# A change to a kernel

A Trainium2 kernel in Tile for eight cores. Each change is traced through the code before it is run; then its result is given, and at the end why.

## The inputs

From the reference program:

~~~python
kernel_name = 'mk_conv_attn_hybrid_d2_conv_nchw768_r4_f5f95c'
~~~

The reference program's inputs, by name, type and shape, before any split over the cores:

~~~text
x: bfloat16 [8, 192, 16, 16]
L0_conv_conv_w: bfloat16 [192, 220]
L0_conv_conv_b: bfloat16 [192]
L1_attn_wq: bfloat16 [192, 192]
L1_attn_wk: bfloat16 [192, 192]
L1_attn_wv: bfloat16 [192, 192]
L1_ffn_Wg: bfloat16 [8, 192]
L1_ffn_bg: bfloat16 [8]
L1_ffn_W1: bfloat16 [8, 469, 192]
L1_ffn_W2: bfloat16 [8, 469, 192]
L1_ffn_W3: bfloat16 [8, 192, 469]
~~~

## The kernel

This version passes the check below.

~~~python
import numpy as np
import ml_dtypes
from concourse import mybir
import concourse.bass as bass
from concourse.libnrt import PhysicalAddress, logical_to_physical_core_id
from concourse.replica_groups import get_dma_mask_from_physical
BF = mybir.dt.bfloat16
F = mybir.dt.float32
R = mybir.dt.float32r
I32 = mybir.dt.int32
U32 = mybir.dt.uint32
OP = mybir.AluOpType
AF = mybir.ActivationFunctionType
AX = mybir.AxisListType
PE = mybir.EngineType.PE
def input_shard_spec():
    a = ("core_a", "core_b", "hbm")
    return {
        "x": (a, None, None, None),
        "L1_ffn_W1": (a, None, None),
        "L1_ffn_W2": (a, None, None),
        "L1_ffn_W3": (a, None, None),
    }
def _consts():
    p = np.arange(128)
    r, wp = p >> 4, p & 15
    par = (np.arange(32) >> 4)[None, :]
    w = (np.arange(32) & 15)[None, :]
    dy = r[:, None] - 3 - par
    ok = (dy >= -3) & (dy <= 3)
    masks = [(wp[:, None] == w + s * dy) & ok for s in (1, 0, -1)]
    causal = np.where(p[None, :] <= p[:, None], 0.0, -1e30)
    upper = (p[:, None] < p[None, :]).astype(np.float64)
    iota = np.broadcast_to(np.arange(256)[None, :], (128, 256))
    cb = np.concatenate([causal, upper] + masks + [iota], axis=1)
    eall = np.zeros((28, 30, 16))
    for q in range(28):
        eall[q, q + 1, :] = 1.0
    grp = np.zeros((128, 96))
    c = np.arange(96)
    grp[:96] = (c[:, None] // 6 == c[None, :] // 6) / 6.0
    cf = np.concatenate([np.eye(128), grp], axis=1)
    bf = ml_dtypes.bfloat16
    return cb.astype(bf), np.ascontiguousarray(cf.astype(np.float32)), eall.reshape(28, 480).astype(bf)
def kernel(tc, ins, outs):
    nc = tc.nc
    x, out = ins["x"], outs[0]
    V, S, G, T = nc.vector, nc.scalar, nc.gpsimd, nc.tensor
    cbn, cfn, ean = _consts()
    cb_d = nc.inline_tensor(cbn, name="kconst_b")
    cf_d = nc.inline_tensor(cfn, name="kconst_f")
    ea_d = nc.inline_tensor(ean, name="kconst_e")
    G8 = [list(range(8))]
    ET = mybir.EngineType
    with tc.sbuf_pool(name="sb", bufs=1) as sb, tc.psum_pool(name="ps", bufs=7) as ps, tc.psum_pool(name="pw", bufs=1) as psw:
        oall = [sb.tile([128 - 64 * k, 7, 256], BF, name=f"oall{k}") for k in range(2)]
        ob = [sb.tile([128 - 64 * k, 256], BF, name=f"ob{k}") for k in range(2)]
        with tc.manual_schedule(engines={ET.PE, ET.DVE, ET.Activation, ET.Pool, ET.SP}):
            def st(shape, dt, name):
                return sb.tile(shape, dt, name=name)
            def bank(shape, dt, name):
                return ps.tile(shape, dt, tag="bank", name=name)
            W1, W2, W3 = ins["L1_ffn_W1"][0], ins["L1_ffn_W2"][0], ins["L1_ffn_W3"][0]
            xt = st([96, 2, 256], BF, "xt")
            cf = st([128, 224], F, "cf")
            cw = st([96, 2, 220], BF, "cw")
            cb = st([128, 608], BF, "cb")
            eall = st([28, 480], BF, "eall")
            wm = st([67, 2, 7, 192], BF, "wm")
            w3 = st([96, 2, 384], BF, "w3")
            w3z = st([96, 2, 128], BF, "w3z")
            wqkv = st([96, 3, 2, 192], BF, "wqkv")
            cbias = st([96, 2], BF, "cbias")
            wg = st([8, 192], BF, "wg")
            bg = st([128, 8], BF, "bg")
            def load_qkv(eng, i, n):
                eng.dma_start(out=wqkv[:, i], in_=ins[n].rearrange("(k p) e -> p k e", p=96))
            nc.sync.dma_start(out=xt[:], in_=x[0].rearrange("(k p) h w -> p k (h w)", p=96))
            nc.scalar.dma_start(out=cf[:], in_=cf_d[:, :])
            nc.sync.dma_start(out=wm[:, 0], in_=W1.rearrange("(p k) d -> p k d", p=67))
            nc.scalar.dma_start(out=wm[:, 1], in_=W2.rearrange("(p k) d -> p k d", p=67))
            nc.gpsimd.dma_start(out=wg[:], in_=ins["L1_ffn_Wg"][:, :])
            nc.sync.dma_start(out=cw[:], in_=ins["L0_conv_conv_w"].rearrange("(k p) c -> p k c", p=96))
            load_qkv(nc.sync, 1, "L1_attn_wk")
            load_qkv(nc.sync, 0, "L1_attn_wq")
            nc.gpsimd.dma_start(out=eall[:], in_=ea_d[:, :])
            nc.gpsimd.dma_start(out=cbias[:], in_=ins["L0_conv_conv_b"].rearrange("(k p) -> p k", p=96))
            load_qkv(nc.sync, 2, "L1_attn_wv")
            nc.sync.dma_start(out=cb[:], in_=cb_d[:, :])
            nc.sync.dma_start(out=w3[:], in_=W3[:, 0:384].rearrange("(k p) f -> p k f", p=96))
            V.memset(w3z[:, :, 0:43], 0.0)
            nc.sync.dma_start(out=w3z[:, :, 43:128], in_=W3[:, 384:469].rearrange("(k p) f -> p k f", p=96))
            nc.gpsimd.dma_start(out=bg[:], in_=ins["L1_ffn_bg"][:].partition_broadcast(128))
            causal, upper = cb[:, 0:128], cb[:, 128:256]
            masks = cb[:, 256:352].rearrange("p (m q) -> p m q", m=3)
            iota = cb[:, 352:608]
            identf, grp = cf[:, 0:128], cf[0:96, 128:224]
            NS = 258
            fv = st([96, 2, 22, 16], BF, "fv")
            fh = st([96, 2, 22, 16], BF, "fh")
            onesb = st([128, 256], BF, "onesb")
            mhalf = st([128, 2], F, "mhalf")
            actw = st([128, 1], F, "actw")
            one = st([128, 1], F, "one")
            zst = st([128, 3, NS], BF, "zst")
            hb = st([128, 4, NS], BF, "hb")
            mine = st([128, 1410], BF, "mine")
            mine3 = st([128, 768], BF, "mine3")
            V.memset(mhalf[:], -0.5)
            V.memset(one[:], 1.0)
            S.activation(out=actw[:], in_=one[:], func=AF.Sqrt)
            V.memset(onesb[:], 1.0)
            wbank = psw.tile([128, 512], F, name="wbank")
            def warm(n):
                for _ in range(n):
                    T.matmul(wbank[:, 0:256], lhsT=onesb[:, 0:128], rhs=onesb[:], start=True, stop=True)
            warm(14)
            for f_ in (fv, fh):
                V.memset(f_[:, :, 0:3], 0.0)
                V.memset(f_[:, :, 19:22], 0.0)
            V.memset(zst[:, :, 0:1], 0.0)
            V.memset(zst[:, :, NS - 1:NS], 0.0)
            V.memset(zst[64:128, 1], 0.0)
            V.memset(zst[0:64, 2], 0.0)
            wid = st([1, 16], I32, "wid")
            wida = st([1, 10], I32, "wida")
            sgn = st([1, 8], F, "sgn")
            V.memset(sgn[:, 0:4], 1.0)
            V.memset(sgn[:, 4:8], -1.0)
            V.memset(wida[:, 8:9], 1)
            V.memset(wida[:, 9:10], -1)
            V.memset(hb[:, :, 0:1], 0.0)
            V.memset(hb[:, :, NS - 1:NS], 0.0)
            V.memset(mine[:].rearrange("p (b c) -> p b c", b=3)[:, :, 469:470], 0.0)
            every = st([128, 8, 1410], BF, "every")
            every3 = st([128, 8, 768], BF, "every3")
            identb = st([128, 128], BF, "identb")
            identr = st([128, 128], R, "identr")
            bst = st([96, 2, 6], F, "bst")
            mv = st([96, 2, 2], F, "mv")
            gq = st([96, 2], F, "gq")
            gv = st([96, 2], F, "gv")
            gsd = st([96, 2], F, "gsd")
            nsd = st([128, 2], F, "nsd")
            grs = st([96, 2], F, "grs")
            gnb = st([96, 2], F, "gnb")
            f = st([96, 2, 256], R, "f")
            fsq = st([96, 2, 256], BF, "fsq")
            cct = st([28, 192], BF, "cct")
            cwt = st([96, 2, 192], R, "cwt")
            wgb = st([96, 2, 8], BF, "wgb")
            wgs = st([128, 8], F, "wgs")
            gx = st([96, 228], R, "gx")
            wx = st([128, 4, 2, 192], BF, "wx")
            qkt = st([96, 2, 2, 192], R, "qkt")
            qkm = st([96, 3, 2], F, "qkm")
            bt = st([96, 2, 192], R, "bt")
            wvt = st([96, 2, 192], R, "wvt")
            wvc = st([96, 2, 210], R, "wvc")
            cbf = st([96, 2], F, "cbf")
            bgf = st([128, 8], F, "bgf")
            n2 = st([128, 2], F, "n2")
            rn = st([128, 2], R, "rn")
            mt = st([128, 4, 8, 32], BF, "mt")
            sc = float(192.0 ** -0.5)
            def expand(kind):
                pwx = bank([128, 2, 192], F, "pwx")
                for par in range(2):
                    s0 = (7 * kind - par + 1) * 16
                    T.matmul(pwx[:, par], lhsT=eall[:, s0:s0 + 128], rhs=cct[:], start=True, stop=True)
                return lambda: S.copy(out=wx[:, kind], in_=pwx[:])
            def wblock(i, parts):
                pw = bank([128, 7, 68], BF, "pw")
                for k in range(7):
                    for o0, m, c0, n in parts:
                        T.transpose(out=pw[o0:o0 + n, k, 0:67], in_=wm[:, m, k, c0:c0 + n], identity=identb[:67, :67])
                return lambda eng: eng(out=mine[:, 470 * i:470 * i + 469].rearrange("p (a b) -> p b a", b=7), in_=pw[:, :, 0:67])
            def gram(g_, f_, k):
                for j in range(8):
                    T.matmul(
                        g_[:, j], lhsT=f_[:, k, 2 * j:2 * j + 8].rearrange("p a b -> p (a b)"),
                        rhs=f_[:, k, 2 * j + 3:2 * j + 5].rearrange("p a b -> p (a b)"),
                        start=(k == 0 and j == 0), stop=(k == 1), skip_group_check=True,
                    )
            def maskmul(m):
                V.tensor_tensor(
                    out=mt[:, m], in0=(gV if m < 3 else gH)[:],
                    in1=masks[:, m if m < 3 else 1].unsqueeze(1).to_broadcast([128, 8, 32]), op=OP.mult,
                )
            def contract(m):
                for par in range(2):
                    for ko in range(2):
                        if m < 3:
                            o = po[ko].rearrange("p (j a w) -> p j a w", j=8, a=2)[:, :, par]
                        else:
                            o = po[ko].rearrange("p (h j a) -> p j a h", j=8, a=2)[:, :, par]
                        T.matmul(
                            o, lhsT=wx[:, m, par, 96 * ko:96 * ko + 96],
                            rhs=mt[:, m].rearrange("p j (a w) -> p j a w", a=2)[:, :, par],
                            start=False, stop=(m == 3 and par == 1), skip_group_check=True,
                        )
            gg = gx[:, 96:132].rearrange("p (k c) -> p k c", k=2)
            V.memset(gg[:, :, 8:16].bitcast(F), 0.0)
            V.memset(gx[:, 112:114].bitcast(F), 1.0 / 256.0)
            V.memset(gx[:, 130:132].bitcast(F), 1.0 / 256.0)
            for k in range(2):
                V.bn_stats(out=bst[:, k], in_=xt[:, k])
            for k in range(2):
                V.bn_aggr(out=mv[:, k], in_=bst[:, k])
            for k in range(2):
                V.scalar_tensor_tensor(out=mv[:, k, 1:2], in0=mv[:, k, 0:1], scalar=mv[:, k, 0:1], in1=mv[:, k, 1:2], op0=OP.mult, op1=OP.add)
            G.tensor_copy(out=identr[:], in_=identf)
            G.tensor_copy(out=gx[:, 0:96], in_=identf[:96, :96])
            G.tensor_copy(out=gx[:, 132:228], in_=identf[:96, :96])
            S.copy(out=identb[:], in_=identf)
            for o_ in oall:
                G.memset(o_[:], 0.0)
            pg = bank([96, 2, 2], F, "pg")
            T.matmul(pg[:].rearrange("p a b -> p (a b)"), lhsT=grp, rhs=mv[:].rearrange("p a b -> p (a b)"), start=True, stop=True)
            pgt = wbank[0:96, 256:272].rearrange("p (k e) -> p k e", k=2)
            for k in range(2):
                T.matmul(pgt[:, k], lhsT=wg[:, 96 * k:96 * k + 96], rhs=identb[:8, :8], start=True, stop=True)
            ev0 = wblock(0, [(0, 0, 0, 128)])
            ev2 = wblock(2, [(0, 0, 128, 64), (64, 1, 128, 64)])
            pcw = bank([96, 2, 192], BF, "pcw")
            pcc = bank([28, 192], BF, "pcc")
            for ko in range(2):
                T.transpose(out=pcc[:, 96 * ko:96 * ko + 96], in_=cw[:, ko, 192:220], identity=identb[:96, :96])
            for kc in range(2):
                for ko in range(2):
                    T.transpose(out=pcw[:, kc, 96 * ko:96 * ko + 96], in_=cw[:, ko, 96 * kc:96 * kc + 96], identity=identb[:96, :96])
            S.activation(out=gq[:], in_=pg[:, :, 0], func=AF.Square)
            V.scalar_tensor_tensor(out=gv[:], in0=pg[:, :, 1], scalar=1e-5, in1=gq[:], op0=OP.add, op1=OP.subtract)
            S.activation(out=gsd[:], in_=gv[:], func=AF.Sqrt)
            ev0(S.copy)
            V.reciprocal(out=grs[:], in_=gsd[:])
            V.scalar_tensor_tensor(out=gnb[:], in0=pg[:, :, 0], scalar=-1.0, in1=grs[:], op0=OP.mult, op1=OP.mult)
            ev1 = wblock(1, [(0, 1, 0, 128)])
            pqk = [bank([96, 2, 192], BF, f"pqk{i}") for i in range(2)]
            for i in (1, 0):
                for ke in range(2):
                    for kd in range(2):
                        T.transpose(out=pqk[i][:, ke, 96 * kd:96 * kd + 96], in_=wqkv[:, i, kd, 96 * ke:96 * ke + 96], identity=identb[:96, :96])
            pqs = bank([96, 384], F, "pqs")
            def sums(i):
                for ke in range(2):
                    for kd in range(2):
                        c_ = 2 * i + ke
                        T.matmul(pqs[:, 64 * c_:64 * c_ + 64], lhsT=wqkv[:, i, kd, 96 * ke:96 * ke + 96], rhs=onesb[:96, 0:64], start=(c_ == 2 and kd == 0), stop=(kd == 1), skip_group_check=True)
            sums(1)
            S.activation(out=fsq[:, 1], in_=xt[:, 1], func=AF.Square, bias=gnb[:, 1:2], scale=grs[:, 1:2])
            V.tensor_scalar(out=f[:, 0], in0=xt[:, 0], scalar1=grs[:, 0:1], scalar2=gnb[:, 0:1], op0=OP.mult, op1=OP.add)
            V.tensor_tensor(out=fsq[:, 0], in0=f[:, 0].bitcast(F), in1=f[:, 0].bitcast(F), op=OP.mult)
            V.tensor_scalar(out=f[:, 1], in0=xt[:, 1], scalar1=grs[:, 1:2], scalar2=gnb[:, 1:2], op0=OP.mult, op1=OP.add)
            V.tensor_copy(out=cct[:], in_=pcc[:])
            V.tensor_copy(out=gg[:, :, 0:8], in_=pgt)
            V.tensor_copy(out=wgb[:], in_=gg[:, :, 0:8].bitcast(F))
            S.copy(out=cwt[:], in_=pcw[:])
            ev1(S.copy)
            pn2 = bank([128, 2], F, "pn2")
            for k in (1, 0):
                for tt in range(2):
                    T.matmul(pn2[:, tt:tt + 1], lhsT=fsq[:, k, 128 * tt:128 * tt + 128], rhs=onesb[:96, 0:1], start=(k == 1 and tt == 0), stop=(k == 0), skip_group_check=True)
            S.activation(out=nsd[:], in_=pn2[:], func=AF.Sqrt)
            V.tensor_scalar(out=n2[:], in0=nsd[:], scalar1=1e-12, scalar2=None, op0=OP.max)
            with nc.allow_low_precision(reason="f32r operand of the broadcast matmul"):
                V.reciprocal(out=rn[:], in_=n2[:])
            ev2(S.copy)
            with tc.collective(replica_groups=G8, shared_outs=[every[:]], sems=1, stream="w") as cc:
                (recv,) = cc.sems
                cc.remote_dma_broadcast_einops(every[:], mine[:], remote_sem=recv, repeat="R p f -> S p R f")
                cc.wait_inc(recv, 16, acquire=[every[:]])
            sums(0)
            sums(2)
            V.tensor_scalar(out=qkm[:].rearrange("p a b -> p (a b)"), in0=pqs[:, 0:384:64], scalar1=-1.0 / 192.0, scalar2=None, op0=OP.mult)
            for ke in range(2):
                S.activation(out=qkt[:, 1, ke], in_=pqk[1][:, ke], func=AF.Identity, bias=qkm[:, 1, ke:ke + 1])
            V.tensor_tensor(out=qkt[:, 0], in0=pqk[0][:], in1=qkm[:, 0].unsqueeze(2).to_broadcast([96, 2, 192]), op=OP.add)
            po = [bank([96, 256], F, f"po{ko}") for ko in range(2)]
            for ko in range(2):
                for k in range(2):
                    T.matmul(po[ko][:], lhsT=cwt[:, k, 96 * ko:96 * ko + 96], rhs=f[:, k], start=(k == 0), stop=False, skip_group_check=True)
            pws = wbank[:, 272:280]
            for k in range(2):
                T.matmul(pws, lhsT=onesb[0:96, 0:128], rhs=wgb[:, k], start=(k == 0), stop=(k == 1))
            pvt = bank([96, 2, 192], BF, "pvt")
            for ke in range(2):
                for kd in range(2):
                    T.transpose(out=pvt[:, ke, 96 * kd:96 * kd + 96], in_=wqkv[:, 2, kd, 96 * ke:96 * ke + 96], identity=identb[:96, :96])
            prn = bank([96, 256], F, "prn")
            for tt in range(2):
                T.matmul(prn[:, 128 * tt:128 * tt + 128], lhsT=rn[:, tt:tt + 1].to_broadcast([128, 96]), rhs=identr[:], start=(tt == 0), stop=(tt == 1), skip_group_check=True)
            for k in range(2):
                V.tensor_tensor(out=fv[:, k, 3:19, :].rearrange("p h w -> p (h w)"), in0=prn[:], in1=f[:, k].bitcast(F), op=OP.mult)
            for ko in range(2):
                T.matmul(po[ko][:], lhsT=identb[:96, :96], rhs=xt[:, ko], start=False, stop=False, skip_group_check=True)
            wc0 = expand(0)
            wc1 = expand(1)
            for k in range(2):
                S.copy(out=fh[:, k, 3:19, :], in_=fv[:, k, 3:19, :].rearrange("p h w -> p w h"))
            wc0()
            wc1()
            V.tensor_scalar(out=wgs[:], in0=pws, scalar1=-256.0 / 192.0, scalar2=None, op0=OP.mult)
            V.tensor_copy(out=bgf[:], in_=bg[:])
            V.tensor_copy(out=cbf[:], in_=cbias[:])
            gV = bank([128, 8, 32], F, "gV")
            gram(gV, fv, 0)
            gram(gV, fv, 1)
            gH = bank([128, 8, 32], F, "gH")
            gram(gH, fh, 0)
            gram(gH, fh, 1)
            wc2 = expand(2)
            wc2()
            for m in range(4):
                maskmul(m)
            wc3 = expand(3)
            wc3()
            contract(0)
            contract(1)
            contract(2)
            contract(3)
            for ke in range(2):
                S.activation(out=wvt[:, ke], in_=pvt[:, ke], func=AF.Identity, bias=qkm[:, 2, ke:ke + 1])
            pb = bank([96, 2, 192], F, "pb")
            for kd in range(2):
                for ke in range(2):
                    T.matmul(pb[:, kd], lhsT=qkt[:, 1, ke, 96 * kd:96 * kd + 96], rhs=qkt[:, 0, ke], start=(ke == 0), stop=(ke == 1))
            x2r = st([96, 2, 256], R, "x2r")
            x2l = st([96, 2, 256], R, "x2l")
            x2f = st([96, 256], F, "x2f")
            xsq = st([96, 2, 256], BF, "xsq")
            V.tensor_scalar(out=x2r[:, 0], in0=po[0][:], scalar1=cbf[:, 0:1], scalar2=None, op0=OP.add)
            S.activation(out=x2r[:, 1], in_=po[1][:], func=AF.Identity, bias=cbf[:, 1:2])
            S.activation(out=bt[:], in_=pb[:], func=AF.Copy, scale=sc)
            S.activation(out=xsq[:, 1], in_=x2r[:, 1].bitcast(F), func=AF.Square)
            S.activation(out=x2f[:], in_=po[1][:], func=AF.Identity, bias=cbf[:, 1:2])
            G.tensor_tensor(out=x2l[:, 1], in0=x2f[:], in1=x2r[:, 1].bitcast(F), op=OP.subtract)
            V.tensor_tensor(out=xsq[:, 0], in0=x2r[:, 0].bitcast(F), in1=x2r[:, 0].bitcast(F), op=OP.mult)
            V.scalar_tensor_tensor(out=x2l[:, 0], in0=po[0][:], scalar=cbf[:, 0:1], in1=x2r[:, 0].bitcast(F), op0=OP.add, op1=OP.subtract)
            pxt = bank([128, 2, 228], F, "pxt")
            def tokens(src, first, ks=(0, 1)):
                for k in ks:
                    for tt in range(2):
                        T.matmul(pxt[:, tt, 96 * k:96 * k + 114], lhsT=src[:, k, 128 * tt:128 * tt + 128], rhs=gx[:, 114 * k:114 * k + 114], start=(first and k == 0 and tt == 0), stop=not first, skip_group_check=True)
            pvx = bank([96, 2, 210], F, "pvx")
            for ke in range(2):
                for kd in range(2):
                    T.matmul(pvx[:, kd, 96 * ke:96 * ke + 114], lhsT=wvt[:, ke, 96 * kd:96 * kd + 96], rhs=gx[:, 114 * ke:114 * ke + 114], start=(ke == 0 and kd == 0), stop=(ke == 1), skip_group_check=True)
            warm(2)
            tokens(x2r, True)
            psq = bank([128, 2], F, "psq")
            for k in range(2):
                for tt in range(2):
                    T.matmul(psq[:, tt:tt + 1], lhsT=xsq[:, k, 128 * tt:128 * tt + 128], rhs=onesb[:96, 0:1], start=(k == 0 and tt == 0), stop=(k == 1), skip_group_check=True)
            py = [bank([96, 256], F, f"py{kd}") for kd in range(2)]
            for kd in (1, 0):
                for k in range(2):
                    T.matmul(py[kd][:], lhsT=bt[:, k, 96 * kd:96 * kd + 96], rhs=x2r[:, k], start=(k == 0), stop=(k == 1))
            msq = st([128, 2], F, "msq")
            va = st([128, 2], F, "va")
            rst = st([128, 2], F, "rst")
            rstr = st([128, 2], R, "rstr")
            yr = st([96, 2, 256], R, "yr")
            va0 = st([128, 2], F, "va0")
            V.tensor_scalar(out=msq[:], in0=pxt[:, :, 112], scalar1=256.0 / 192.0, scalar2=None, op0=OP.mult)
            V.tensor_tensor(out=msq[:], in0=msq[:], in1=msq[:], op=OP.mult)
            V.tensor_scalar(out=va0[:], in0=psq[:], scalar1=1.0 / 192.0, scalar2=1e-5, op0=OP.mult, op1=OP.add)
            V.tensor_tensor(out=va[:], in0=va0[:], in1=msq[:], op=OP.subtract)
            S.copy(out=wvc[:], in_=pvx[:])
            S.activation(out=nsd[:], in_=va[:], func=AF.Sqrt)
            S.activation(out=actw[:], in_=one[:], func=AF.Exp)
            V.tensor_copy(out=yr[:, 1], in_=py[1][:])
            with nc.allow_low_precision(reason="f32r operand of the broadcast matmul"):
                V.reciprocal(out=rstr[:], in_=nsd[:])
            V.tensor_copy(out=yr[:, 0], in_=py[0][:])
            V.reciprocal(out=rst[:], in_=nsd[:])
            psc = [bank([128, 256], F, f"psc{tt}") for tt in range(2)]
            prs = bank([128, 256], F, "prs")
            rsb = st([128, 256], F, "rsb")
            vr = st([128, 2, 210], R, "vr")
            def score(tt):
                n = 128 * tt + 128
                T.matmul(psc[tt][:, n - 128:n], lhsT=identb[:], rhs=causal, start=True, stop=False, skip_group_check=True)
                for k in (1, 0):
                    T.matmul(psc[tt][:, 0:n], lhsT=x2r[:, k, 128 * tt:128 * tt + 128], rhs=yr[:, k, 0:n], start=False, stop=(k == 0), skip_group_check=True)
            tokens(x2l, False, (0,))
            for tt in range(2):
                T.matmul(prs[:, 128 * tt:128 * tt + 128], lhsT=rstr[:, tt:tt + 1].to_broadcast([128, 128]), rhs=identr[:], start=(tt == 0), stop=(tt == 1), skip_group_check=True)
            V.tensor_copy(out=rsb[:], in_=prs[:])
            score(0)
            score(1)
            tokens(x2l, False, (1,))
            pv = bank([128, 2, 210], F, "pv")
            for ut in (1, 0):
                for k in range(2):
                    T.matmul(pv[:, ut], lhsT=x2r[:, k, 128 * ut:128 * ut + 128], rhs=wvc[:, k], start=(k == 0), stop=(k == 1))
            mx = st([128, 2], F, "mx")
            nb = st([128, 2], F, "nb")
            lsum = st([128, 2], F, "lsum")
            rl = st([128, 2], F, "rl")
            sd = st([128, 2, 256], F, "sd")
            pr = st([128, 2, 256], R, "pr")
            ptr = st([128, 3, 128], R, "ptr")
            t2 = st([128, 2, 228], F, "t2")
            xtk = st([128, 2, 210], F, "xtk")
            for tt in range(2):
                n = 128 * tt + 128
                V.tensor_tensor_reduce(out=sd[:, tt, 0:n], in0=psc[tt][:, 0:n], in1=rsb[:, 0:n], scale=1.0, scalar=-3.0e38, op0=OP.mult, op1=OP.max, accum_out=mx[:, tt:tt + 1])
                V.scalar_tensor_tensor(out=nb[:, tt:tt + 1], in0=mx[:, tt:tt + 1], scalar=-1.0, in1=rst[:, tt:tt + 1], op0=OP.mult, op1=OP.mult)
                S.activation(out=pr[:, tt, 0:n], in_=sd[:, tt, 0:n], func=AF.Exp, bias=nb[:, tt:tt + 1], scale=rst[:, tt:tt + 1], accum_out=lsum[:, tt:tt + 1])
            ppt = [bank([128, 2, 128], R, f"ppt{tt}") for tt in range(2)]
            def turnp(tt):
                for ut in range(tt + 1):
                    T.transpose(out=ppt[tt][:, ut], in_=pr[:, tt, 128 * ut:128 * ut + 128], identity=identr[:])
                for ut in range(tt + 1):
                    V.tensor_copy(out=ptr[:, tt + ut], in_=ppt[tt][:, ut])
                V.reciprocal(out=rl[:, tt:tt + 1], in_=lsum[:, tt:tt + 1])
            V.tensor_scalar(out=vr[:, 1], in0=pv[:, 1], scalar1=rst[:, 1:2], scalar2=None, op0=OP.mult)
            warm(3)
            turnp(0)
            V.tensor_scalar(out=vr[:, 0], in0=pv[:, 0], scalar1=rst[:, 0:1], scalar2=None, op0=OP.mult)
            warm(2)
            turnp(1)
            for tt in range(2):
                S.copy(out=xtk[:, tt], in_=pxt[:, tt, 0:210])
            S.activation(out=actw[:], in_=one[:], func=AF.Sqrt)
            pat = []
            for tt in range(2):
                p_ = bank([128, 210], F, "pat")
                pat.append(p_)
                for ut in range(tt + 1):
                    T.matmul(p_[:], lhsT=ptr[:, tt + ut], rhs=vr[:, ut], start=(ut == 0), stop=(ut == tt))
            pw3 = bank([128, 4, 192], BF, "pw3")
            for ft in range(4):
                for k in range(2):
                    T.transpose(out=pw3[:, ft, 96 * k:96 * k + 96], in_=w3z[:, k] if ft == 3 else w3[:, k, 128 * ft:128 * ft + 128], identity=identb[:96, :96])
            S.copy(out=mine3[:], in_=pw3[:].rearrange("p a b -> p (a b)"))
            warm(2)
            ve2 = st([128, 2], F, "ve2")
            r2 = st([128, 2], F, "r2")
            lg = st([128, 2, 8], F, "lg")
            m8 = st([128, 2, 8], F, "m8")
            i8 = st([128, 2, 8], U32, "i8")
            rt = st([128, 2, 20], BF, "rt")
            lt, oh = rt[:, :, 0:8], rt[:, :, 12:20]
            t2b = st([128, 2, 192], BF, "t2b")
            zb = st([128, 2, 256], BF, "zb")
            ssq = st([128, 2], F, "ssq")
            be2 = st([128, 2], F, "be2")
            sd2 = st([128, 2], F, "sd2")
            sq2 = st([128, 2, 2, 96], F, "sq2")
            tch = t2[:].rearrange("p t (k c) -> p t k c", k=2)[:, :, :, 0:96]
            for tt in range(2):
                V.scalar_tensor_tensor(out=t2[:, tt, 0:210], in0=pat[tt][:], scalar=rl[:, tt:tt + 1], in1=xtk[:, tt], op0=OP.mult, op1=OP.add)
            for tt in range(2):
                V.tensor_tensor_reduce(out=sq2[:, tt], in0=tch[:, tt], in1=tch[:, tt], scale=1.0, scalar=192e-5, op0=OP.mult, op1=OP.add, accum_out=ssq[:, tt:tt + 1])
            V.scalar_tensor_tensor(out=be2[:], in0=t2[:, :, 112], scalar=-(256.0 / 192.0) ** 2, in1=t2[:, :, 112], op0=OP.mult, op1=OP.mult)
            V.scalar_tensor_tensor(out=ve2[:], in0=ssq[:], scalar=1.0 / 192.0, in1=be2[:], op0=OP.mult, op1=OP.add)
            S.activation(out=sd2[:], in_=ve2[:], func=AF.Sqrt)
            G.tensor_copy(out=t2b[:].rearrange("p t (k c) -> p t k c", k=2), in_=tch)
            with tc.collective(replica_groups=G8, shared_outs=[every3[:]], sems=1, stream="w3") as cc:
                (recv,) = cc.sems
                cc.remote_dma_broadcast_einops(every3[:], mine3[:], remote_sem=recv, repeat="R p f -> S p R f")
                cc.wait_inc(recv, 16, acquire=[every3[:]])
            for tt in range(2):
                V.scalar_tensor_tensor(out=lg[:, tt], in0=wgs[:], scalar=t2[:, tt, 112:113], in1=t2[:, tt, 96:104], op0=OP.mult, op1=OP.add)
            nm2 = st([128, 2], F, "nm2")
            for tt in range(2):
                V.scalar_tensor_tensor(out=lg[:, tt], in0=bgf[:], scalar=sd2[:, tt:tt + 1], in1=lg[:, tt], op0=OP.mult, op1=OP.add)
            V.max(out=m8[:, 0], in_=lg[:, 0])
            V.reciprocal(out=r2[:], in_=sd2[:])
            V.max(out=m8[:, 1], in_=lg[:, 1])
            V.max_index(out=i8[:, 0], in_max=m8[:, 0], in_values=lg[:, 0])
            V.scalar_tensor_tensor(out=nm2[:], in0=t2[:, :, 112], scalar=-256.0 / 192.0, in1=r2[:], op0=OP.mult, op1=OP.mult)
            V.max_index(out=i8[:, 1], in_max=m8[:, 1], in_values=lg[:, 1])
            io8 = iota[:, 0:8].rearrange("p (a b) -> p a b", a=2)[:, ::-1].unsqueeze(1).to_broadcast([128, 2, 2, 4])
            idx = i8[:, :, 0:1].to_broadcast([128, 2, 4])
            idx2 = i8[:, :, 0:1].unsqueeze(2).to_broadcast([128, 2, 2, 4])
            V.tensor_tensor(out=lt.rearrange("p t (a b) -> p t a b", a=2), in0=io8, in1=idx2, op=OP.is_gt)
            V.tensor_tensor(out=oh.rearrange("p t (a b) -> p t a b", a=2), in0=io8, in1=idx2, op=OP.is_equal)
            V.tensor_tensor(out=rt[:, :, 8:12], in0=iota[:, 4:8].unsqueeze(1).to_broadcast([128, 2, 4]), in1=idx, op=OP.is_lt)
            S.activation(out=actw[:], in_=mhalf[:, 0:1], func=AF.Silu)
            zmain = [zb[:, tt, 0:192].rearrange("p (k c) -> p k c", k=2) for tt in range(2)]
            G.tensor_scalar(out=zmain[0], in0=tch[:, 0], scalar1=r2[:, 0:1], scalar2=nm2[:, 0:1], op0=OP.mult, op1=OP.add)
            S.activation(out=zmain[1], in_=tch[:, 1], func=AF.Identity, bias=nm2[:, 1:2], scale=r2[:, 1:2])
            for tt in range(2):
                G.tensor_copy(out=zb[:, tt, 192:256], in_=zb[:, tt, 128:192])
            warm(12)
            pout = [bank([128 - 64 * k, 256], F, f"pout{k}") for k in range(2)]
            for k in range(2):
                for tt in range(2):
                    T.matmul(pout[k][:, 128 * tt:128 * tt + 128], lhsT=t2b[:, tt, 128 * k:128 + 64 * k], rhs=identb[:], start=(tt == 0), stop=False, skip_group_check=True)
            pcnt = bank([128, 20], F, "pcnt")
            ppos = bank([128, 2, 8], F, "ppos")
            for tt in range(2):
                for q in range(2):
                    T.matmul(ppos[:, tt], lhsT=onesb[:, 0:128], rhs=lt[:, q], start=(q == 0), stop=False)
                T.matmul(ppos[:, tt], lhsT=upper, rhs=oh[:, tt], start=False, stop=(tt == 0))
                if tt == 1:
                    T.matmul(ppos[:, tt], lhsT=onesb[:, 0:128], rhs=oh[:, 0], start=False, stop=True)
            for q in range(2):
                T.matmul(pcnt[:], lhsT=onesb[:, 0:128], rhs=rt[:, q], start=(q == 0), stop=(q == 1))
            pc = st([1, 16], F, "pc")
            ov = st([1, 2, 8], F, "ov")
            tw = st([1, 8], F, "tw")
            c0 = pc[:, 0:8]
            cn = pc[:, 8:16].rearrange("p (a b) -> p a b", a=2)[:, ::-1]
            h2_ = lambda ap: ap.rearrange("p (a b) -> p a b", a=2)
            pj = st([128, 2, 8], F, "pj")
            pos = st([128, 2], F, "pos")
            pt = st([128, 2, 256], BF, "pt")
            for tt in range(2):
                V.tensor_tensor_reduce(out=pj[:, tt], in0=ppos[:, tt], in1=oh[:, tt], scale=1.0, scalar=0.0, op0=OP.mult, op1=OP.add, accum_out=pos[:, tt:tt + 1])
            def perm(tt):
                V.tensor_scalar(out=pt[:, tt], in0=iota, scalar1=pos[:, tt:tt + 1], scalar2=None, op0=OP.is_equal)
            perm(0)
            S.copy(out=pc[:], in_=pcnt[0:1, 4:20])
            perm(1)
            V.scalar_tensor_tensor(out=h2_(ov[:, 0]), in0=h2_(c0), scalar=1.0, in1=cn, op0=OP.add, op1=OP.is_lt)
            V.scalar_tensor_tensor(out=h2_(ov[:, 1]), in0=h2_(c0), scalar=1.0, in1=cn, op0=OP.add, op1=OP.is_ge)
            V.scalar_tensor_tensor(out=wida[:, 0:8], in0=c0, scalar=1.0, in1=sgn[:], op0=OP.add, op1=OP.mult)
            V.scalar_tensor_tensor(out=tw[:], in0=c0, scalar=1.0, in1=ov[:, 0], op0=OP.add, op1=OP.mult)
            V.scalar_tensor_tensor(out=h2_(wid[:, 8:16]), in0=cn, scalar=1.0, in1=h2_(ov[:, 1]), op0=OP.min, op1=OP.add)
            V.scalar_tensor_tensor(out=h2_(wid[:, 0:8]), in0=cn, scalar=1.0, in1=h2_(tw[:]), op0=OP.max, op1=OP.add)
            T.matmul(wbank[:, 0:256], lhsT=every[:, 0, 0:128], rhs=onesb[:], start=True, stop=True)
            warm(4)
            pz = [bank([128, 256], F, f"pz{b}") for b in range(2)]
            for b in (0, 1):
                for tt in range(2):
                    T.matmul(pz[b][:], lhsT=zb[:, tt, 128 * b:128 * b + 128], rhs=pt[:, tt], start=(tt == 0), stop=(tt == 1))
            ptt = st([128, 2, 256], BF, "ptt")
            ppt2 = bank([128, 2, 256], BF, "ppt2")
            for sl in range(2):
                for tt in range(2):
                    T.transpose(out=ppt2[:, sl, 128 * tt:128 * tt + 128], in_=pt[:, tt, 128 * sl:128 * sl + 128], identity=identb[:])
            def load(t_, n):
                return list(nc.values_load_multi_w_load_instructions(
                    t_[0:1, 0:n], engines=[PE], min_val=-257, max_val=257, skip_runtime_bounds_check_because="token counts of 256 tokens")[1])
            va_, vb_ = load(wida, 10), load(wid, 16)
            for e in (0, 4):
                T.move_shape(
                    [T.shape_register(e + i) for i in range(4)],
                    [[(va_[8 if e < 4 else 9], vb_[e + i]), (va_[e + i], vb_[8 + e + i]), (va_[8], va_[8]), (va_[8], va_[8])] for i in range(4)])
            S.copy(out=zst[:, 0, 1:257], in_=pz[0][:])
            S.copy(out=zst[0:64, 1, 1:257], in_=pz[1][0:64])
            V.tensor_copy(out=zst[64:128, 2, 1:257], in_=pz[1][64:128])
            V.tensor_copy(out=ptt[:], in_=ppt2[:])
            def sh(ap_l, e):
                return ap_l.shape_from_register(T.shape_register(e))
            def span(ap, e):
                return sh(ap[:, 0:NS] if e < 4 else ap[:, NS - 1::-1], e)
            passes = (3, 4, 2, 5, 1, 6, 0, 7)
            sg = st([128, 4, NS], F, "sg")
            yb = st([128, 2, 2, 256], BF, "yb")
            def up(ft):
                h1 = bank([128, NS], F, "h1")
                h2 = bank([128, NS], F, "h2")
                for m, h_ in ((0, h1), (1, h2)):
                    for e in passes:
                        w0 = every[:, e, 470 * m + ft * 128 - (43 if ft == 3 else 0):][:, 0:128]
                        w1_ = every[:, e, 940 + ft * 128 - (43 if ft == 3 else 0):][:, 0:128]
                        T.matmul(span(h_, e), lhsT=w0, rhs=span(zst[:, 0], e), start=True, stop=False)
                        T.matmul(span(h_, e), lhsT=w1_, rhs=span(zst[:, 1 + m], e), start=False, stop=True)
                S.activation(out=sg[:, ft, 1:257], in_=h1[:, 1:257], func=AF.Silu)
                V.tensor_tensor(out=hb[:, ft, 1:257], in0=h2[:, 1:257], in1=sg[:, ft, 1:257], op=OP.mult)
            def down(half, dt):
                yk = bank([128, NS], F, "yk")
                for e in passes:
                    for i, ft in enumerate((2 * half, 2 * half + 1)):
                        w_ = every3[:, e, 192 * ft + 64 * dt:][:, 0:128]
                        T.matmul(span(yk, e), lhsT=w_, rhs=span(hb[:, ft], e), start=(i == 0), stop=(i == 1))
                copy(0 if half == 1 else 1, yb[:, half, dt], yk[:, 1:257])
            up(0)
            for ft in range(1, 4):
                up(ft)
            pys = [bank([128, 2, 128], F, f"pys{dt}") for dt in range(2)]
            ys = st([128, 2, 2, 128], BF, "ys")
            def copy(k, out_, in_):
                if k == 1:
                    V.tensor_copy(out=out_, in_=in_)
                else:
                    S.copy(out=out_, in_=in_)
            def turn(dt, half):
                for sl in range(2):
                    T.matmul(pys[dt][:, sl], lhsT=yb[:, half, dt, 128 * sl:128 * sl + 128], rhs=identb[:], start=(half == 0 and sl == 0), stop=(half == 1), skip_group_check=True)
                if half == 1:
                    copy(0, ys[:, dt], pys[dt][:])
            def place(k):
                for sl in range(2):
                    T.matmul(pout[k][:], lhsT=ys[:, k, sl, 64 * k:128], rhs=ptt[:, sl], start=False, stop=(sl == 1), skip_group_check=True)
                copy(0, ob[k][:], pout[k][:])
            down(0, 0)
            down(1, 0)
            down(0, 1)
            turn(0, 0)
            turn(0, 1)
            down(1, 1)
            place(0)
            turn(1, 0)
            turn(1, 1)
            place(1)
        parts = [(0, slice(0, 48)), (0, slice(48, 80)), (0, slice(80, 128)), (1, slice(0, 64))]
        with tc.collective(replica_groups=G8, shared_outs=[o_[:] for o_ in oall], sems=4, stream="o") as cc:
            for arm in tc.SwitchCoreId([ET.Pool, ET.SP], n=128):
                rank = arm.logical % 8
                here = arm.pa.phys
                lead = logical_to_physical_core_id(arm.logical - rank, arm.node_id_4)
                to = PhysicalAddress.from_phys(lead, node_id=arm.node_id_4)
                if rank == 0:
                    cc.wait_entry_barrier(synchronizes=[o_[:] for o_ in oall])
                    nc.gpsimd.dma_start(out=out[0, 128:192].rearrange("p h w -> p (h w)"), in_=ob[1][:])
                    nc.sync.dma_start(out=out[0, 0:128].rearrange("p h w -> p (h w)"), in_=ob[0][:])
                    sent = sum(get_dma_mask_from_physical(logical_to_physical_core_id(arm.logical + r, arm.node_id_4), here).bit_count() for r in range(1, 8))
                    for i, (k, c_) in enumerate(parts):
                        cc.wait_inc(cc.sems[i], sent, acquire=[oall[k][c_]])
                        nc.sync.dma_start(out=out[1:8, 128 * k + c_.start:128 * k + c_.stop].rearrange("b p h w -> p b (h w)"), in_=oall[k][c_])
                else:
                    mask = get_dma_mask_from_physical(here, lead)
                    for i, (k, c_) in enumerate(parts):
                        cc.remote_dma(oall[k][c_, rank - 1], ob[k][c_], remote_sem=cc.sems[i], pid=to.pnc, routing_id=to.rid, dma_engine_mask=mask)
~~~

## The check

Each version is built for the chip and then run in the instruction-level simulator with its race detector on. The run must end, and the outputs must be finite and agree with the reference within bounds. A version can fail by a data race, a semaphore race, a deadlock, NaN or inf, wrong values, a read of memory that it has not written, or a refusal by the build. The simulator fills memory that was never written with NaN and refuses most reads of bytes that still belong to an earlier tile. Tile gives a tile its slot at its first write; tiles of one tag take their slots in the order in which the code first writes them, while other ready work may be reordered; a deadlock over slots is found when the kernel is built.

## Change 1, to the kernel above

~~~diff
--- before.py
+++ after.py
@@ -114,6 +114,8 @@
             def warm(n):
                 for _ in range(n):
                     T.matmul(wbank[:, 0:256], lhsT=onesb[:, 0:128], rhs=onesb[:], start=True, stop=True)
+            eps2 = st([128, 1], F, "eps2")
+            V.memset(eps2[:], 1e-5)
             warm(14)
             for f_ in (fv, fh):
                 V.memset(f_[:, :, 0:3], 0.0)
@@ -452,11 +454,11 @@
             tch = t2[:].rearrange("p t (k c) -> p t k c", k=2)[:, :, :, 0:96]
             for tt in range(2):
                 V.scalar_tensor_tensor(out=t2[:, tt, 0:210], in0=pat[tt][:], scalar=rl[:, tt:tt + 1], in1=xtk[:, tt], op0=OP.mult, op1=OP.add)
-            for tt in range(2):
-                V.tensor_tensor_reduce(out=sq2[:, tt], in0=tch[:, tt], in1=tch[:, tt], scale=1.0, scalar=192e-5, op0=OP.mult, op1=OP.add, accum_out=ssq[:, tt:tt + 1])
+            G.scalar_tensor_tensor(out=sq2[:, 0], in0=tch[:, 0], scalar=1.0, in1=tch[:, 0], op0=OP.mult, op1=OP.mult, accum_out=ssq[:, 0:1])
+            V.tensor_tensor_reduce(out=sq2[:, 1], in0=tch[:, 1], in1=tch[:, 1], scale=1.0, scalar=0.0, op0=OP.mult, op1=OP.add, accum_out=ssq[:, 1:2])
             V.scalar_tensor_tensor(out=be2[:], in0=t2[:, :, 112], scalar=-(256.0 / 192.0) ** 2, in1=t2[:, :, 112], op0=OP.mult, op1=OP.mult)
             V.scalar_tensor_tensor(out=ve2[:], in0=ssq[:], scalar=1.0 / 192.0, in1=be2[:], op0=OP.mult, op1=OP.add)
-            S.activation(out=sd2[:], in_=ve2[:], func=AF.Sqrt)
+            S.activation(out=sd2[:], in_=ve2[:], func=AF.Sqrt, bias=eps2[:])
             G.tensor_copy(out=t2b[:].rearrange("p t (k c) -> p t k c", k=2), in_=tch)
             with tc.collective(replica_groups=G8, shared_outs=[every3[:]], sems=1, stream="w3") as cc:
                 (recv,) = cc.sems
~~~

### Trace

1. Hunks in order.
   - Hunk 1: adds SBUF tile `eps2` [128, 1] F and `V.memset(eps2[:], 1e-5)` before `warm(14)`.
   - Hunk 2a: the sum of squares for tt=0 moves to `G.scalar_tensor_tensor(... accum_out=ssq[:, 0:1])`. It reads `tch[:, 0]` and writes `sq2[:, 0]` and `ssq[:, 0:1]`.
   - Hunk 2b: tt=1 stays on V, with its seed changed from 192e-5 to 0.0.
   - Hunk 2c: the Sqrt that writes `sd2` gains `bias=eps2[:]`.
   - No PSUM bank, pool tag or hand-written semaphore changes.

2. `eps2`. Does anything read it before it is written? Its only writer is the early memset and its only reader is `S.activation(out=sd2[:], ... bias=eps2[:])`, far later. The name is new and `sb` has bufs=1, so it shares a slot with no other tile. Its [128, 1] shape is the per-partition bias pointer that the Trainium skill's ScalarE page allows, and fp32 is already used for `gnb` and `nb`. The growth is 4 bytes of data per partition before padding. The tile is written and sound.

3. Epsilon arithmetic. Before: ssq = 192e-5 + sum, so ssq/192 = 1e-5 + sum/192, and ve2 = that + be2. After: ve2 = sum/192 + be2 and sd2 = sqrt(1.0·ve2 + 1e-5). These agree up to rounding. Does any other line use `ve2` or `ssq` and so lose the epsilon? `ve2` is read only by the Sqrt, and `ssq` only by the line that writes `ve2`. `r2` and `lg` read `sd2`, which includes the epsilon. Dropping the seed is therefore consistent, provided both columns of `ssq` hold a sum.

4. Shapes of the moved operation. `t2` is [128, 2, 228], and the rearrangement gives k stride 114 and c 0:96. `tch[:, 0]` is [128, 2, 96], covering columns 0..95 and 114..209. The write `t2[:, tt, 0:210]` covers both runs, so no NaN is read. `sq2[:, 0]` is [128, 2, 96] and `ssq[:, 0:1]` is [128, 1]. All are SBUF F tiles, so the rule that GpSimd cannot touch PSUM is respected. The shapes fit.

5. Ordering. Can V read `ssq` before G finishes? `ve2` reads all of `ssq`; Tile records the G write of column 0 and the V write of column 1 and generates the waits. G reads `t2` after V writes it, another tracked dependency. On the G queue, the next instruction is `G.tensor_copy(out=t2b...)`, which reads `tch` and writes `t2b`; it reads nothing that the new operation writes. Each Q7 core serves the same 16 partitions in both operations, so no data crosses cores. `be2` on V only reads `t2`. Nothing new waits in a circle: G waits for V's `t2`, then V waits for G's `ssq`. No race or deadlock appears.

6. Legality on the engine. The kernel's other Pool compute is `tensor_copy`, `memset`, `tensor_tensor` and `tensor_scalar`, none with an accumulator. All printed `accum_out` uses are on V or S. Is an accumulator output available on Pool? The Trainium skill describes it for VectorE as a main instruction plus an accumulator read, and for ScalarE as an engine accumulator. Its GPSIMD page describes a Q7 software loop with separate lanes and lists no accumulator or fused scalar-tensor-tensor reduction. Whether the builder accepts this form is not shown by any printed line. The operand form depends on hardware that the skill places on other engines, so a build refusal is a concrete possibility.

7. Meaning of that accumulator, if accepted. The moved call has op0=mult and op1=mult, with no separate reduction operator. In `tensor_tensor_reduce`, op1=add is the reduction. If `accum_out` here adds the results, column 0 is the sum of squares and the values are right. If it folded with op1, the 192 squares would be multiplied and tokens 0..127 would be normalised wrongly. The Trainium skill does not say which applies to this call.

8. Weighing. Memory, epsilon, shapes and ordering close on printed lines. The exposed place is `G.scalar_tensor_tensor(..., accum_out=ssq[:, 0:1])`, which combines an engine and an accumulator used nowhere else in the kernel. A refusal would come at build, ahead of any numerical difference from step 7. The forecast is a build refusal, held with moderate confidence; if the form is accepted with add as its fold, the version should pass.

Verdict before the run: the build refuses it (chance of passing: 42 in 100).

### Result

The version was refused by the build.

~~~text
ValueError: I-573: Engine Pool is invalid for TensorScalarPtr instruction. Must be DVE. A scalar_tensor_tensor runs only on the Vector engine (DVE), and the compiler refuses the program. Use nc.vector.scalar_tensor_tensor
~~~

## Trying a fix

Step 6 named the place. I-573 rejects engine Pool for `TensorScalarPtr`, the form of `G.scalar_tensor_tensor(out=sq2[:, 0], ...)`, and demands DVE. Pool can keep the squares through `tensor_tensor`, already used for `x2l`; ScalarE's `accum_out`, already used for `lsum`, can supply the sum of column 0.

~~~diff
--- before.py
+++ after.py
@@ -455,5 +455,6 @@
             for tt in range(2):
                 V.scalar_tensor_tensor(out=t2[:, tt, 0:210], in0=pat[tt][:], scalar=rl[:, tt:tt + 1], in1=xtk[:, tt], op0=OP.mult, op1=OP.add)
-            G.scalar_tensor_tensor(out=sq2[:, 0], in0=tch[:, 0], scalar=1.0, in1=tch[:, 0], op0=OP.mult, op1=OP.mult, accum_out=ssq[:, 0:1])
+            G.tensor_tensor(out=sq2[:, 0], in0=tch[:, 0], in1=tch[:, 0], op=OP.mult)
+            S.activation(out=sq2[:, 0].rearrange("p k c -> p (k c)"), in_=sq2[:, 0].rearrange("p k c -> p (k c)"), func=AF.Copy, accum_out=ssq[:, 0:1])
             V.tensor_tensor_reduce(out=sq2[:, 1], in0=tch[:, 1], in1=tch[:, 1], scale=1.0, scalar=0.0, op0=OP.mult, op1=OP.add, accum_out=ssq[:, 1:2])
             V.scalar_tensor_tensor(out=be2[:], in0=t2[:, :, 112], scalar=-(256.0 / 192.0) ** 2, in1=t2[:, :, 112], op0=OP.mult, op1=OP.mult)
~~~

The Pool instruction becomes a plain product, and the 192 squares of tokens 0 to 127 are summed by an fp32 activation before `ve2` reads `ssq`. The copy onto itself names the same elements in the same order, and no new tile or slot is added. Pool, ScalarE, then VectorE wait in one direction. The remaining risk is a restriction on Copy with an accumulator; a pass is expected. Chance of passing: 88 in 100.

The patched version passed the check.

The run confirms that the build takes a Pool product followed by a ScalarE sum and that the values stay within bounds; the patched version was not run on a chip. The patch cures the fault. It gives up the single Pool instruction: column 0 now needs two, with a ScalarE wait on Pool. One ScalarE `Square` with `accum_out` is another possible mend, and would leave Pool no part of the work on column 0.

## Why change 1 failed

The rule comes from the build's message: a `scalar_tensor_tensor` runs only on the Vector engine. By that wording the engine alone decides; the accumulator, the shapes and the values do not enter. Before the change, every `scalar_tensor_tensor` in the kernel was issued on `V`, and column 0 of `ssq` came from a `tensor_tensor_reduce` on `V` too. The Trainium skill's page on ScalarE activation tables says that the accumulator output adds the fp32 results along the free dim, which is why the copy yields the sum.

On a chip. The build refuses this version, so no program exists and nothing reaches a chip.

The trace in hindsight. The forecast was right. Step 6 decided it by asking whether Pool may run the moved call, but it leaned on the accumulator: "The operand form depends on hardware that the skill places on other engines". The message objects to the instruction on Pool as such, with or without `accum_out`. Step 6 admitted that acceptance "is not shown by any printed line", so its refusal was an inference.

Step 7's doubt, whether the accumulator of the refused call folds with `op1` or adds, stays open, since that call never ran. Step 3's epsilon arithmetic holds, and the patched version keeps that form.

To carry over. When a change moves an operation to another engine, check that the engine accepts that very instruction before weighing operands, ordering or values; `scalar_tensor_tensor` is Vector-only by the message here.
